# A change to a kernel

A Trainium2 kernel in raw Bass. Each change is traced through the code before it is run; then its result is given, and at the end why.

## The inputs

From the reference program:

~~~python
kernel_name = 'mk_vit_tower_d1_tok_img512_r4_1a7c7f'
~~~

The reference program's inputs, by name, type and shape:

~~~text
x: float32 [32, 1, 128, 128]
L0_tok_W1_w: float32 [128, 256]
L0_tok_W1_b: float32 [128]
L0_tok_W1_sw: float32 [128, 256]
L0_tok_W1_sb: float32 [128]
L0_tok_W2_w: float32 [128, 256]
L0_tok_W2_b: float32 [128]
L0_tok_W2_sw: float32 [128, 256]
L0_tok_W2_sb: float32 [128]
L0_tok_W3_w: float32 [128, 128]
L0_tok_W3_b: float32 [128]
L0_tok_eps_in1: float32 [256]
L0_tok_eps_out1: float32 [128]
L0_tok_eps_in2: float32 [256]
L0_tok_eps_out2: float32 [128]
L0_attn_kernel: float32 [24, 128, 64]
L0_attn_head_kernel: float32 [512, 128]
L0_ffn_ln_g: float32 [128]
L0_ffn_ln_b: float32 [128]
L0_ffn_w_r: float32 [8, 128]
L0_ffn_b_r: float32 [8]
L0_ffn_W1: float32 [8, 128, 512]
L0_ffn_b1: float32 [8, 512]
L0_ffn_W2: float32 [8, 512, 128]
L0_ffn_b2: float32 [8, 128]
~~~

## The kernel

This version passes the check below. Parts that the changes do not touch are left out, as marked.

~~~python
from contextlib import ExitStack
import concourse.bass as bass
from concourse import mybir
F32 = mybir.dt.float32
BF16 = mybir.dt.bfloat16
I32 = mybir.dt.int32
U32 = mybir.dt.uint32
ALU = mybir.AluOpType
ACT = mybir.ActivationFunctionType
AX_X = mybir.AxisListType.X
P = 128
IMAGES, SIDE, PATCH = 32, 128, 16
L = (SIDE // PATCH) ** 2
D = 128
PIX = PATCH * PATCH
NTOK = IMAGES * L
HEADS, HD = 8, 64
PAIRS = HEADS // 2
EXPERTS, HID = 8, 512
FC = HID // P
GROUP = 256
GROUPS = NTOK // GROUP
TILES = GROUP // P
IPG = GROUP // L
IPT = P // L
BANK = 512
EPS = 1e-5
ROWLEN = D + 1
EXPERT_TILE = 256
TAIL = 2 * GROUP + EXPERT_TILE
REGION = NTOK + TAIL
IDLE_ROWS = EXPERTS * REGION
TAIL_ROWS = EXPERTS * TAIL
C_IDENT = 0
C_UPPER = C_IDENT + P
C_POS = C_UPPER + P
C_IOTA = C_POS + D
C_EBASE = C_IOTA + TILES * EXPERTS
C_DEST = C_EBASE + TILES * EXPERTS
C_STEP = C_DEST + 2 * TILES
C_FULL = C_STEP + EXPERTS
C_BASE = C_FULL + EXPERTS
C_LOWER = C_BASE + EXPERTS
C_TAIL = C_LOWER + EXPERTS * EXPERTS
TAIL_R = TAIL // P
C_END = C_TAIL + EXPERTS * TAIL_R
T_W = 0
T_SW = T_W + 2 * 2 * P
T_EI = T_SW + 2 * 2 * P
T_VEC = T_EI + 4
T_W3 = T_VEC + 6
T_ROUTER = T_W3 + P
T_B1 = T_ROUTER + EXPERTS
T_END = T_B1 + EXPERTS * FC
R_EO = 0
R_B3 = R_EO + 2 * P
R_G = R_B3 + D
R_B = R_G + D
R_BR = R_B + D
R_B2 = R_BR + EXPERTS
R_END = R_B2 + EXPERTS * D
def constants():
# ... lines 63 to 73 left out
    c[:, C_IOTA:C_EBASE] = np.tile(np.arange(EXPERTS), TILES)
    c[:, C_EBASE:C_DEST] = np.tile(np.arange(EXPERTS) * REGION, TILES)
# ... lines 76 to 86 left out
def vit_tower(nc, patches, small, rows, attn, E_W1, E_W2, consts, out):
    rows_dram = nc.dram_tensor("expert_rows", [IDLE_ROWS + EXPERTS * EXPERT_TILE, ROWLEN], F32, kind="Internal").ap()
    mixed_dram = nc.dram_tensor("chosen_rows", [2 * NTOK + TAIL_ROWS, D], F32, kind="Internal").ap()
    ctx = ExitStack()
    with ctx:
        def sb(name, shape, dt=F32):
            return ctx.enter_context(nc.sbuf_tensor(name, shape, dt))
        def sem(name):
            return ctx.enter_context(nc.semaphore(name))
# ... lines 96 to 189 left out
        cnt = sb("cnt", [P, 2, EXPERTS])
        over = sb("over", [P, EXPERTS, EXPERTS])
        steps = sb("steps", [P, 2, EXPERTS])
        before = sb("before", [P, EXPERTS, EXPERTS])
# ... lines 194 to 196 left out
        work = [sb(f"work{n}", [P, 3, EXPERTS], I32) for n in range(2)]
        fill = sb("fill", [P, EXPERTS], I32)
        ring = sb("ring", [P, 2, 2, ROWLEN])
        xe = [sb(f"xe{h}", [P, ROWLEN]) for h in range(2)]
        xeT = sb("xeT", [P, EXPERT_TILE])
        hid = sb("hid", [P, FC, EXPERT_TILE])
        idx_next = sb("idx_next", [P, 2], U32)
        idx_now = [sb(f"idx_now{h}", [P, 1], U32) for h in range(2)]
# ... lines 205 to 207 left out
        ps = ctx.enter_context(nc.psum_tensor("ps", [P, 8, BANK], F32))
        S_BANK, V_BANK, PT_BANK, O_BANK, Z_BANK, N_BANK = 0, 2, 3, 4, 5, 7
        VALUES_BANKS = (V_BANK, O_BANK)
        ROUTER_BANK, ROWS_BANK = PT_BANK, S_BANK + 1
        HID_BANKS = (0, 1, 5, 6)
        names = """cst_in small_in rows_in attn_in x_in0 x_in1 x_in2 ew_in noise_a noise_step w_noise
            bias_ready posb bf_ready run0 tail_ready qkT_p qkTs
            embed_p gpre_ready up_ready clip_ready exp_ready num_ready den_ready log_ready rec_ready fac_step
            gu_ready gnu_ready mT_ready w3_p ln1_step ln1_ln ln1_guess xn_ready xnT_p xnT_ready
            z_p z_out s_p v_p vs_ready soft_max soft_sub soft_sum soft_rec e_ready prob_ready pt_p probT_ready pv_p
            o_ready wo_p h1_ready hh_ready hy_ready ln2_step ln2_ln ln2_guess send_step send_ready hft_p hfT_ready
            lg_p route_step gate_exp gate_step rank_p slot_ready scattered
            full_p full_step rest_p rest_step work_ready tail_out idle_out fill_p fill_step xe_in ring_free xe_ready xet_p xeT_ready hid_p
            hid_ready y_p ye_ready idx_step idx_ready0 idx_ready1 y_out0 y_out1 fin_in0 fin_in1 fin_in2 fin_in3 mix_step out_done passed""".split()
        s = {n: sem(n) for n in names}
        def wait(eng, name, g, per=1, k=0):
            if isinstance(g, int) and g < 0:
                return
            eng.wait_ge(s[name], g * per + k + 1)
        LN1, LN2, ROUTE = 9, 11, 16
        def entry(eng, n, what, lo, hi):
            return eng.value_load(work[n // EXPERTS][0:1, what, n % EXPERTS:n % EXPERTS + 1], min_val=lo, max_val=hi)
        def end_of(eng, n):
            if n % EXPERTS == 0:
                eng.wait_ge(s["work_ready"], n // EXPERTS + 1)
            return entry(eng, n, 0, 1, 6 * EXPERTS)
        def expert_steps(eng, step, between):
            first, end = 0, end_of(eng, 0)
            for n in range(2 * EXPERTS):
                after = []
                def load(n=n, after=after):
                    if n + 1 < 2 * EXPERTS:
                        after.append(end_of(eng, n + 1))
                with eng.Fori(first, end) as j:
                    step(n % EXPERTS, j, load)
                between(n)
                first, end = end, (after or [None])[0]
        def apart(eng):
            eng.sem_inc(s["passed"])
        def g_is_last(g):
            return isinstance(g, int) and g == GROUPS - 1
        FIRST_STEP, LOOP_FROM, LOOP_TO, LAST_STEP = -3, 2, GROUPS - 3, GROUPS - 1
        def rows_at(g):
            return N_BANK if g_is_last(g) else ROWS_BANK
        def router_at(g, col, width):
            bank, base = (N_BANK, GROUP) if g_is_last(g) else (ROUTER_BANK, 0)
            return ps[:, bank, base + col:base + col + width]
        def has(g):
            return not isinstance(g, int) or 0 <= g < GROUPS
        def all_steps(eng, step):
            for g in range(FIRST_STEP, LOOP_FROM):
                step(g)
            with eng.Fori(LOOP_FROM, LOOP_TO) as g:
                step(g)
            for g in range(LOOP_TO, LAST_STEP + 1):
                step(g)
        def h_at(g):
            return h_all[:, g, :, :] if isinstance(g, int) else \
                h_all[:].rearrange("p g i d -> p (g i) d")[:, bass.ds(g * TILES, TILES), :]
        def h_tile(g, i):
            return h_all[:, g, i, :] if isinstance(g, int) else \
                h_all[:].rearrange("p g i d -> p (g i d)")[:, bass.ds(g * (TILES * D) + i * D, D)]
        def ring_at(j):
            return ring[:].rearrange("p j h c -> p (j h) c")[:, bass.ds((j % 2) * 2, 2), :]
        def z_src(q):
            return ps[:, Z_BANK + (q + 1) % 2, :].rearrange("p (h b t) -> p h b t", h=2, b=IPG)
        def z_dst(q):
            return zs[:, :, 2 * q:2 * q + 2, :].rearrange("p b h t -> p h b t")
        block = ctx.enter_context(nc.Block())
        @block.sync
        def _(sp):
            sp.dma_start(sm[:], small).then_inc(s["small_in"], 16)
            sp.dma_start(row[:], rows.partition_broadcast(P)).then_inc(s["rows_in"], 16)
            sp.dma_start(at[:].rearrange("p a b c -> p (a b c)"), attn).then_inc(s["attn_in"], 16)
            sp.wait_ge(s["x_in2"], 16)
            sp.dma_start(ew1[:].rearrange("p e f -> p (e f)"), E_W1).then_inc(s["ew_in"], 16)
            sp.dma_start(ew2[:].rearrange("p e c d -> p (e c d)"), E_W2).then_inc(s["ew_in"], 16)
            sp.wait_ge(s["tail_ready"], 2)
            sp.dma_start(rows_dram[IDLE_ROWS:IDLE_ROWS + EXPERT_TILE, :].rearrange("(p r) c -> p r c", p=P),
                         tail[:, 0, 0:EXPERT_TILE // P, :]).then_inc(s["idle_out"], 16)
            sp.wait_ge(s["fill_step"], 1)
            for e in range(EXPERTS):
                n = sp.value_load(fill[0:1, e:e + 1], min_val=0, max_val=NTOK)
                dst = rows_dram[bass.ds(n + e * REGION, TAIL), :]
                sp.dma_start(dst.rearrange("(p r) c -> p r c", r=TAIL_R), tail[:, e, :, :])\
                    .then_inc(s["tail_out"], 16)
            def load_step(j, at_row):
                sp.wait_ge(s["ring_free"], j + 1)
                apart(sp)
                sp.dma_start(ring_at(j), rows_dram[bass.ds(at_row, EXPERT_TILE), :].rearrange("(h p) c -> p h c", p=P))\
                    .then_inc(s["xe_in"], 16)
                sp.wait_ge(s["xe_in"], (j + 1) * 16)
                apart(sp)
            total = 0
            sp.wait_ge(s["idle_out"], 16)
            sp.wait_ge(s["work_ready"], 1)
            for n in range(2 * EXPERTS):
                if n % EXPERTS == 0:
                    sp.wait_ge(s["scattered"], 16 * (GROUPS - 1 + n // EXPERTS) * 2 * TILES)
                if n == EXPERTS:
                    sp.wait_ge(s["work_ready"], 2)
                first_row = entry(sp, n, 2, 0, IDLE_ROWS)
                c = entry(sp, n, 1, 1, EXPERTS)
                with sp.Fori(0, c) as i:
                    load_step(i + total, i * EXPERT_TILE + first_row)
                total = entry(sp, n, 0, 1, 6 * EXPERTS)
            load_step(total, 0)
            load_step(total + 1, 0)
            for h in range(2):
                sp.wait_ge(s[f"y_out{h}"], (total + 1) * 16)
            ncol = 4
            mv_ = mixed_dram[0:2 * NTOK, :].rearrange("(k t p) d -> k p t d", k=2, p=P)
            for q in range(NTOK // P // ncol):
                cols = slice(ncol * q, ncol * q + ncol)
                sp.dma_start(first[:, cols, :], mv_[0][:, cols, :]).then_inc(s[f"fin_in{q}"], 16)
                sp.dma_start(second[:, cols, :], mv_[1][:, cols, :]).then_inc(s[f"fin_in{q}"], 16)
            ov = out.rearrange("a l d -> (a l) d").rearrange("(t p) d -> p t d", p=P)
            for q in range(NTOK // P // ncol):
                cols = slice(ncol * q, ncol * q + ncol)
                sp.wait_ge(s["mix_step"], 8 * (q + 1))
                sp.dma_start(ov[:, cols, :], first[:, cols, :]).then_inc(s["out_done"], 16)
            sp.wait_ge(s["out_done"], 16 * (NTOK // P // ncol))
        @block.gpsimd
        def _(pool):
# ... lines 332 to 341 left out
            def probabilities(g, i):
                wait(pool, "e_ready", g, TILES, i)
                wait(pool, "soft_rec", g, TILES, i)
                wait(pool, "pt_p", g - 1, TILES, i)
                pool.tensor_tensor(prob[:, i, :, :], sx[:, i, :, :],
                                   srec[:, i, :].unsqueeze(2).broadcast_to([P, HEADS, L]), ALU.mult)\
                    .then_inc(s["prob_ready"], 1)
            def rows_to_send(g):
                wait(pool, "hh_ready", g, TILES, 1)
                pool.tensor_tensor(hg[:], hh[:], g_row.unsqueeze(1).broadcast_to([P, TILES, D]), ALU.mult)\
                    .then_inc(s["send_step"], 1)
                if not (isinstance(g, int) and g == 0):
                    pool.wait_ge(s["scattered"], g * (32 * TILES))
                wait(pool, "hft_p", g - 1)
                pool.wait_ge(s["send_step"], g * 4 + 1)
                apart(pool)
                for k in range(2):
                    pool.tensor_copy(send[k][:, :, D], dest[:, k, :]).then_inc(s["send_step"], 1)
                pool.wait_ge(s["send_step"], g * 4 + 2)
                pool.tensor_tensor(send[0][:, :, 0:D], hg[:], b_row.unsqueeze(1).broadcast_to([P, TILES, D]),
                                   ALU.add).then_inc(s["send_ready"], 1)
                pool.wait_ge(s["send_step"], g * 4 + 4)
                apart(pool)
                pool.tensor_scalar(dest[:], dest[:], float(GROUP), None, ALU.add).then_inc(s["send_step"], 1)
            def scatter(g):
                wait(pool, "slot_ready", g)
                wait(pool, "send_ready", g, 2, 1)
                pool.wait_ge(s["send_step"], g * 4 + 5)
                apart(pool)
                if isinstance(g, int) and g == GROUPS - 2:
                    pool.wait_ge(s["tail_out"], 16 * EXPERTS)
                for n in range(2 * TILES):
                    scatter_tile(n)
            def scatter_tile(n):
                k, i = n // TILES, n % TILES
                pool.indirect_dma_start(rows_dram, bass.IndirectOffsetOnAxis(ap=slot[:, n:n + 1], axis=0),
                                        send[k][:, i, :], None).then_inc(s["scattered"], 16)
            def gate_times_up(g):
                wait(pool, "up_ready", g)
                wait(pool, "gnu_ready", g - 1)
                pool.tensor_tensor(gu[:], gpre[:], up[:], ALU.mult).then_inc(s["gu_ready"], 1)
            def times_numerator(g):
                wait(pool, "num_ready", g)
                wait(pool, "gu_ready", g)
                pool.tensor_tensor(gnu[:], gnum[:], gu[:], ALU.mult).then_inc(s["gnu_ready"], 1)
            def step(g):
                if has(g):
                    probabilities(g, 0)
                if has(g + 3):
                    gate_times_up(g + 3)
                if has(g):
                    probabilities(g, 1)
                if has(g - 1):
                    rows_to_send(g - 1)
                if has(g + 3):
                    times_numerator(g + 3)
                if has(g - 1):
                    scatter(g - 1)
            all_steps(pool, step)
            rows_to_send(GROUPS - 1)
            pool.wait_ge(s["tail_ready"], 2)
            for h in range(2):
                pool.dma_start(mixed_dram[2 * NTOK + h * P:2 * NTOK + (h + 1) * P, :], tail[:, 0, 0, 0:D])\
                    .then_inc(s[f"y_out{h}"], 16)
            def results(e, j, load_end):
                for h in range(2):
                    pool.wait_ge(s["ye_ready"], j * 2 + h + 3)
                    apart(pool)
                    pool.indirect_dma_start(
                        mixed_dram, bass.IndirectOffsetOnAxis(ap=idx_now[h][:, 0:1], axis=0),
                        ye[h][:], None).then_inc(s[f"y_out{h}"], 16)
                load_end()
            def last_rows(n):
                if n == 2:
                    wait(pool, "slot_ready", GROUPS - 1)
                    wait(pool, "send_ready", GROUPS - 1, 2, 1)
                if 2 <= n < 2 + 2 * TILES:
                    scatter_tile(n - 2)
            expert_steps(pool, results, last_rows)
        @block.scalar
        def _(act):
            act.dma_start(cst[:], consts).then_inc(s["cst_in"], 16)
            for n, (a, b) in enumerate(((0, GROUP), (GROUP, 4 * GROUP), (4 * GROUP, NTOK))):
                act.dma_start(xT[:, :, a:b], patches[:, :, a:b]).then_inc(s[f"x_in{n}"], 16)
            act.preload_act_table(ACT.Sqrt)
            act.wait_ge(s["small_in"], 16)
            ei_in = sm[:, T_EI:T_VEC]
# ... lines 429 to 447 left out
            def linears_out(g):
                wait(act, "embed_p", g)
                wait(act, "gu_ready", g - 1)
                act.activation(gpre[:], ps[:, Z_BANK, 0:GROUP], ACT.Identity, bias=bias_tok[:, 0:1])\
                    .then_inc(s["gpre_ready"], 1)
                act.activation(up[:], ps[:, Z_BANK, GROUP:2 * GROUP], ACT.Identity, bias=bias_tok[:, 1:2])\
                    .then_inc(s["up_ready"], 1)
            def gate_exp(g):
                wait(act, "clip_ready", g)
                act.activation(gexp[:], gclip[:], ACT.Exp).then_inc(s["exp_ready"], 1)
            def gate_guess(g):
                wait(act, "den_ready", g)
                act.activation(glog[:], gden[:], ACT.Ln).then_inc(s["log_ready"], 1)
                wait(act, "log_ready", g)
                act.activation(grec[:], glog[:], ACT.Exp, scale=-1.0).then_inc(s["rec_ready"], 1)
            def norm1(g):
                wait(act, "ln1_step", g, LN1, 5)
                act.activation(ln1[:], ve1[:], ACT.Ln).then_inc(s["ln1_ln"], 1)
                wait(act, "ln1_ln", g)
                act.activation(r1[:], ln1[:], ACT.Exp, scale=-0.5).then_inc(s["ln1_guess"], 1)
            def norm1_out(g):
                wait(act, "xnT_p", g)
                wait(act, "v_p", g - 1, TILES, 1)
                act.activation(xnT[:], ps[:, N_BANK, GROUP:2 * GROUP], ACT.Copy).then_inc(s["xnT_ready"], 1)
            def z_out(g, q):
                wait(act, "z_p", g, 4, q)
                act.activation(z_dst(q), z_src(q), ACT.Copy).then_inc(s["z_out"], 1)
            def values(g, i):
                wait(act, "v_p", g, TILES, i)
                wait(act, "pv_p", g - 1, TILES, i)
                act.activation(vs[:, i].rearrange("p b a k -> p (b a k)"), ps[:, VALUES_BANKS[i], :], ACT.Copy)\
                    .then_inc(s["vs_ready"], 1)
            def expo(g, i):
                wait(act, "soft_sub", g, TILES, i)
                act.activation(sx[:, i].rearrange("p h t -> p (h t)"), sx[:, i].rearrange("p h t -> p (h t)"),
                               ACT.Exp).then_inc(s["e_ready"], 1)
            def probs_out(g, i):
                wait(act, "pt_p", g, TILES, i)
                wait(act, "pv_p", g - 1, TILES, i)
                act.activation(probT[:, i].rearrange("p a b -> p (a b)"), ps[:, PT_BANK, :], ACT.Copy)\
                    .then_inc(s["probT_ready"], 1)
            def o_out(g, i):
                wait(act, "pv_p", g, TILES, i)
                wait(act, "wo_p", g - 1)
                act.activation(oT[:, i].rearrange("p a b -> p (a b)"), ps[:, O_BANK, :], ACT.Copy)\
                    .then_inc(s["o_ready"], 1)
            def norm2(g):
                wait(act, "ln2_step", g, LN2, 5)
                act.activation(ln2[:], ve2[:], ACT.Ln).then_inc(s["ln2_ln"], 1)
                wait(act, "ln2_ln", g)
                act.activation(r2[:], ln2[:], ACT.Exp, scale=-0.5).then_inc(s["ln2_guess"], 1)
            def norm2_out(g):
                wait(act, "ln2_step", g, LN2, 10)
                wait(act, "send_step", g - 1, 4, 1)
                apart(act)
                for i in range(TILES):
                    act.activation(hh[:, i, :], h_tile(g, i), ACT.Identity, scale=rstd2[:, 1, i:i + 1],
                                   bias=shift2[:, 1, i:i + 1]).then_inc(s["hh_ready"], 1)
            def add_norm2(g):
                wait(act, "hh_ready", g, TILES, 1)
                apart(act)
                for i in range(TILES):
                    act.activation(h_tile(g, i), h_tile(g, i), ACT.Identity, scale=grow2[:, i:i + 1],
                                   bias=shift2[:, 0, i:i + 1]).then_inc(s["hy_ready"], 1)
            def send_copy(g):
                wait(act, "send_ready", g, 2, 0)
                act.activation(send[1][:, :, 0:D], send[0][:, :, 0:D], ACT.Copy).then_inc(s["send_ready"], 1)
            def hfT_out(g):
                wait(act, "hft_p", g)
                act.activation(hfT[:].rearrange("p i t -> p (i t)"), ps[:, rows_at(g), 0:GROUP], ACT.Copy)\
                    .then_inc(s["hfT_ready"], 1)
            def step(g):
                if has(g):
                    expo(g, 0)
# ... lines 522 to 553 left out
                    z_out(g + 1, 3)
                if has(g - 1):
                    hfT_out(g - 1)
                    add_norm2(g - 1)
                if has(g):
                    o_out(g, 1)
            act.wait_ge(s["bias_ready"], 1)
            all_steps(act, step)
            norm2(GROUPS - 1)
            norm2_out(GROUPS - 1)
            add_norm2(GROUPS - 1)
            act.preload_act_table(ACT.Gelu)
            def hidden(e, j, load_end):
                for f in range(FC):
                    act.wait_ge(s["hid_p"], j * FC + f + 1)
                    act.activation(hid[:, f, :], ps[:, HID_BANKS[f], 0:EXPERT_TILE], ACT.Gelu,
                                   bias=sm[:, T_B1 + e * FC + f:T_B1 + e * FC + f + 1])\
                        .then_inc(s["hid_ready"], 1)
                load_end()
            def last_rows(n):
                if n == 0:
                    send_copy(GROUPS - 1)
                    hfT_out(GROUPS - 1)
            expert_steps(act, hidden, last_rows)
            wait(act, "route_step", GROUPS - 1, ROUTE, 3)
            act.activation(ediff[:], diff[:], ACT.Exp).then_inc(s["gate_exp"], 1)
        @block.vector
        def _(dve):
            dve.wait_ge(s["cst_in"], 16)
            dve.tensor_copy(upper[:], cst[:, C_UPPER:C_UPPER + P]).then_inc(s["bf_ready"], 1)
            dve.wait_ge(s["noise_a"], 6)
# ... lines 585 to 604 left out
            def newton(name, g, per, k, ve, r, n, to):
                dve.scalar_tensor_tensor(n, r, -0.5, r, ALU.mult, ALU.mult).then_inc(s[name], 1)
                wait(dve, name, g, per, k)
                dve.tensor_tensor(n, n, ve, ALU.mult).then_inc(s[name], 1)
                wait(dve, name, g, per, k + 1)
                dve.scalar_tensor_tensor(to, n, 1.5, r, ALU.add, ALU.mult).then_inc(s[name], 1)
                wait(dve, name, g, per, k + 2)
            def gate_clip(g):
                wait(dve, "gpre_ready", g)
                dve.tensor_scalar(gclip[:], gpre[:], 20.0, None, ALU.min).then_inc(s["clip_ready"], 1)
            def gate_fraction(g):
                wait(dve, "exp_ready", g)
                dve.scalar_tensor_tensor(gnum[:], gexp[:], 2.0, gexp[:], ALU.add, ALU.mult).then_inc(s["num_ready"], 1)
                wait(dve, "num_ready", g)
                dve.tensor_scalar(gden[:], gnum[:], 2.0, None, ALU.add).then_inc(s["den_ready"], 1)
            def gated(g):
                wait(dve, "rec_ready", g)
                dve.scalar_tensor_tensor(gleft[:], gden[:], -1.0, grec[:], ALU.mult, ALU.mult)\
                    .then_inc(s["fac_step"], 1)
                wait(dve, "fac_step", g, 2, 0)
                dve.scalar_tensor_tensor(gfac[:], gleft[:], 2.0, grec[:], ALU.add, ALU.mult)\
                    .then_inc(s["fac_step"], 1)
                wait(dve, "fac_step", g, 2, 1)
                wait(dve, "gnu_ready", g)
                wait(dve, "w3_p", g - 1)
                dve.tensor_tensor(mT[:], gfac[:], gnu[:], ALU.mult).then_inc(s["mT_ready"], 1)
            def token_norm(g):
# ... lines 632 to 645 left out
                wait(dve, "ln1_step", g, LN1, 4)
                dve.tensor_scalar(ve1[:], mv1[:, :, 1], EPS, None, ALU.add).then_inc(s["ln1_step"], 1)
            def token_norm_out(g):
                wait(dve, "ln1_guess", g)
                newton("ln1_step", g, LN1, 6, ve1[:], r1[:], n1[:], rstd1[:])
                wait(dve, "xnT_p", g - 1)
                for i in range(TILES):
                    ins = dve.tensor_scalar(xn[:, i, :], h_tile(g, i), mv1[:, i, 0:1], rstd1[:, i:i + 1],
                                            ALU.subtract, ALU.mult)
                    ins.then_inc(s["xn_ready"], 1)
# ... lines 656 to 663 left out
            def soft_b(g, i):
                wait(dve, "e_ready", g, TILES, i)
                dve.tensor_reduce(ssum[:, i, :], sx[:, i], AX_X, ALU.add).then_inc(s["soft_sum"], 1)
                wait(dve, "soft_sum", g, TILES, i)
                dve.reciprocal(srec[:, i, :], ssum[:, i, :]).then_inc(s["soft_rec"], 1)
            def residual(g):
                wait(dve, "wo_p", g)
                h = h_at(g)
                dve.tensor_tensor(h, ps[:, V_BANK, 0:GROUP].rearrange("p (i d) -> p i d", i=TILES), h, ALU.add)\
                    .then_inc(s["h1_ready"], 1)
            def norm2_a(g):
                wait(dve, "h1_ready", g)
                for i in range(TILES):
                    dve.bn_stats(st2[:, i, :], h_tile(g, i)).then_inc(s["ln2_step"], 1)
                for i in range(TILES):
                    wait(dve, "ln2_step", g, LN2, i)
                    apart(dve)
                    dve.bn_aggr(mv2[:, i, :], st2[:, i, :]).then_inc(s["ln2_step"], 1)
                wait(dve, "ln2_step", g, LN2, 3)
                dve.tensor_scalar(ve2[:, 0, :], mv2[:, :, 1], EPS, None, ALU.add).then_inc(s["ln2_step"], 1)
                wait(dve, "ln2_step", g, LN2, 4)
                dve.scalar_tensor_tensor(ve2[:, 1, :], ve2[:, 0, :], EPS, mv2[:, :, 1], ALU.mult, ALU.add)\
                    .then_inc(s["ln2_step"], 1)
            def norm2_b(g):
                wait(dve, "ln2_guess", g)
                wait(dve, "hy_ready", g - 1, TILES, 1)
                newton("ln2_step", g, LN2, 6, ve2[:], r2[:], n2[:], rstd2[:])
                dve.scalar_tensor_tensor(shift2[:], rstd2[:], -1.0, mv2[:, :, 0].unsqueeze(1).broadcast_to([P, 2, TILES]),
                                         ALU.mult, ALU.mult).then_inc(s["ln2_step"], 1)
                dve.tensor_scalar(grow2[:], rstd2[:, 0, :], 1.0, None, ALU.add).then_inc(s["ln2_step"], 1)
            def route_a(g):
                def done(k):
                    wait(dve, "route_step", g, ROUTE, k)
                wait(dve, "lg_p", g)
                dve.tensor_tensor(lg[:], router_at(g, 0, TILES * EXPERTS).rearrange("p (i e) -> p i e", i=TILES),
                                  br_row.unsqueeze(1).broadcast_to([P, TILES, EXPERTS]), ALU.add)\
                    .then_inc(s["route_step"], 1)
                done(0)
                apart(dve)
                for i in range(TILES):
                    dve.max(top[:, i, :], lg[:, i, :]).then_inc(s["route_step"], 1)
                done(2)
                dve.tensor_tensor(diff_at(g), top[:, :, 1], top[:, :, 0], ALU.subtract).then_inc(s["route_step"], 1)
                for i in range(TILES):
                    dve.max_index(topi[:, i, :], top[:, i, :], lg[:, i, :]).then_inc(s["route_step"], 1)
                done(5)
                dve.tensor_copy(topf[:], topi[:, :, 0:2]).then_inc(s["route_step"], 1)
                done(6)
                iota = cst[:, C_IOTA:C_EBASE].rearrange("p (i e) -> p i e", i=TILES)
                for k in range(2):
                    dve.tensor_tensor(onehot[:, k], iota, topf[:, :, k].unsqueeze(2).broadcast_to([P, TILES, EXPERTS]),
                                      ALU.is_equal).then_inc(s["route_step"], 1)
                wait(dve, "rank_p", g - 1)
                dve.tensor_copy(run[:, 0, :], run[:, TILES, :]).then_inc(s["route_step"], 1)
                done(8)
                dve.tensor_tensor(picks[:], onehot[:, 0], onehot[:, 1], ALU.add).then_inc(s["route_step"], 1)
                for i in range(TILES):
                    done(10 + i)
                    dve.tensor_tensor(run[:, i + 1, :], run[:, i, :], picks[:, i, :], ALU.add)\
                        .then_inc(s["route_step"], 1)
            def route_b(g):
                def done(k):
                    wait(dve, "route_step", g, ROUTE, k)
                wait(dve, "rank_p", g)
                dve.tensor_tensor(slot8[:], router_at(g, 32, TILES * EXPERTS).rearrange("p (i e) -> p i e", i=TILES),
                                  cst[:, C_EBASE:C_DEST].rearrange("p (i e) -> p i e", i=TILES), ALU.add)\
                    .then_inc(s["route_step"], 1)
                done(13)
                dve.tensor_tensor(slotk[:], onehot[:], slot8[:].unsqueeze(1).broadcast_to([P, 2, TILES, EXPERTS]),
                                  ALU.mult).then_inc(s["route_step"], 1)
                done(14)
                dve.tensor_reduce(slotf[:], slotk[:], AX_X, ALU.add).then_inc(s["route_step"], 1)
                done(15)
                if not (isinstance(g, int) and g == 0):
                    dve.wait_ge(s["scattered"], g * (32 * TILES))
                dve.tensor_copy(slot[:], slotf[:].rearrange("p k i -> p (k i)")).then_inc(s["slot_ready"], 1)
            def diff_at(g):
                return diff[:, g * TILES:(g + 1) * TILES] if isinstance(g, int) else \
                    diff[:, bass.ds(g * TILES, TILES)]
            def step(g):
# ... lines 744 to 747 left out
                if has(g - 1):
                    norm2_a(g - 1)
                if has(g):
                    soft_b(g, 1)
                if has(g + 3):
                    gate_clip(g + 3)
                if has(g - 1):
                    norm2_b(g - 1)
                if has(g + 2):
                    token_norm(g + 2)
                if has(g + 3):
                    gate_fraction(g + 3)
                if has(g + 2):
                    token_norm_out(g + 2)
                if has(g + 3):
                    gated(g + 3)
                if has(g - 1):
                    route_a(g - 1)
                if has(g):
                    residual(g)
                if has(g - 1):
                    route_b(g - 1)
                if isinstance(g, int) and g == GROUPS - 2:
                    dve.wait_ge(s["fill_p"], 1)
                    dve.tensor_copy(fill[:], router_at(g - 1, 64, EXPERTS)).then_inc(s["fill_step"], 1)
            all_steps(dve, step)
            lower = cst[:, C_LOWER:C_TAIL].rearrange("p (a b) -> p a b", a=EXPERTS)
            def by_expert(v):
                return v.unsqueeze(1).broadcast_to([P, EXPERTS, EXPERTS])
            def full_steps():
                def done(k):
                    dve.wait_ge(s["full_step"], k)
                dve.wait_ge(s["full_p"], 1)
                dve.tensor_copy(cnt[:, 0], router_at(GROUPS - 2, 64, EXPERTS)).then_inc(s["full_step"], 1)
                done(1)
                dve.tensor_tensor(over[:], cnt[:, 0].unsqueeze(2).broadcast_to([P, EXPERTS, EXPERTS]),
                                  by_expert(cst[:, C_FULL:C_BASE]), ALU.is_ge).then_inc(s["full_step"], 1)
                done(2)
                dve.tensor_reduce(steps[:, 0], over[:], AX_X, ALU.add).then_inc(s["full_step"], 1)
                done(3)
                dve.scalar_tensor_tensor(before[:], by_expert(steps[:, 0]), 1.0, lower, ALU.max, ALU.mult)\
                    .then_inc(s["full_step"], 1)
                dve.tensor_scalar(work_f[:, 0, 1, :], steps[:, 0], 1.0, None, ALU.max).then_inc(s["full_step"], 1)
                dve.scalar_tensor_tensor(rel[:], steps[:, 0], 1.0, cst[:, C_BASE:C_LOWER], ALU.min, ALU.mult)\
                    .then_inc(s["full_step"], 1)
                done(4)
                dve.tensor_reduce(work_f[:, 0, 0, :], before[:], AX_X, ALU.add).then_inc(s["full_step"], 1)
                done(6)
                dve.tensor_scalar(work_f[:, 0, 2, :], rel[:], float(IDLE_ROWS), None, ALU.add)\
                    .then_inc(s["full_step"], 1)
                done(8)
                dve.tensor_copy(work[0][:], work_f[:, 0]).then_inc(s["work_ready"], 1)
            def rest_steps():
                def done(k):
                    dve.wait_ge(s["rest_step"], k)
                dve.wait_ge(s["rest_p"], 1)
                dve.tensor_copy(cnt[:, 1], router_at(GROUPS - 1, 64, EXPERTS)).then_inc(s["rest_step"], 1)
                done(1)
                dve.tensor_tensor(over[:], cnt[:, 1].unsqueeze(2).broadcast_to([P, EXPERTS, EXPERTS]),
                                  by_expert(cst[:, C_STEP:C_FULL]), ALU.is_gt).then_inc(s["rest_step"], 1)
                done(2)
                dve.tensor_reduce(rel[:], over[:], AX_X, ALU.add).then_inc(s["rest_step"], 1)
                done(3)
                dve.tensor_tensor(steps[:, 1], rel[:], steps[:, 0], ALU.subtract).then_inc(s["rest_step"], 1)
                done(4)
                dve.scalar_tensor_tensor(before[:], by_expert(steps[:, 1]), 1.0, lower, ALU.max, ALU.mult)\
                    .then_inc(s["rest_step"], 1)
                dve.tensor_scalar(work_f[:, 1, 1, :], steps[:, 1], 1.0, None, ALU.max).then_inc(s["rest_step"], 1)
                dve.scalar_tensor_tensor(work_f[:, 1, 2, :], steps[:, 0], float(EXPERT_TILE),
                                         cst[:, C_EBASE:C_EBASE + EXPERTS], ALU.mult, ALU.add)\
                    .then_inc(s["rest_step"], 1)
                done(5)
                dve.tensor_reduce(ends[:], before[:], AX_X, ALU.add).then_inc(s["rest_step"], 1)
                done(8)
                dve.tensor_scalar(work_f[:, 1, 0, :], ends[:], work_f[:, 0, 0, EXPERTS - 1:EXPERTS], None, ALU.add)\
                    .then_inc(s["rest_step"], 1)
                done(9)
                dve.tensor_copy(work[1][:], work_f[:, 1]).then_inc(s["work_ready"], 1)
            norm2_a(GROUPS - 1)
            full_steps()
            norm2_b(GROUPS - 1)
            dve.nop().then_inc(s["ring_free"], 2)
            dve.nop().then_inc(s["ye_ready"], 2)
            def fetch(j):
                dve.wait_ge(s["xe_in"], (j + 1) * 16)
                src = ring_at(j)
                dve.tensor_copy(xe[0][:], src[:, 0, :]).then_inc(s["xe_ready"], 1)
                dve.tensor_copy(xe[1][:], src[:, 1, :]).then_inc(s["ring_free"], 1)
            def turned(j):
                dve.wait_ge(s["xet_p"], j + 1)
                dve.tensor_copy(xeT[:], ps[:, 2, 0:EXPERT_TILE]).then_inc(s["xeT_ready"], 1)
            def next_places(j):
                dve.wait_ge(s["xe_ready"], j + 1)
                dve.tensor_copy(idx_next[:, 0:1], xe[0][:, D:D + 1]).then_inc(s["idx_step"], 1)
                dve.wait_ge(s["ring_free"], j + 3)
                dve.tensor_copy(idx_next[:, 1:2], xe[1][:, D:D + 1]).then_inc(s["idx_step"], 1)
                dve.wait_ge(s["idx_step"], j * 2 + 2)
            fetch(0)
            turned(0)
            next_places(0)
            fetch(1)
            def results(e, j, load_end):
                dve.wait_ge(s["hid_p"], j * FC + FC)
                turned(j + 1)
                load_end()
                for h in range(2):
                    dve.wait_ge(s[f"y_out{h}"], j * 16 + 16)
                    dve.tensor_copy(idx_now[h][:], idx_next[:, h:h + 1]).then_inc(s[f"idx_ready{h}"], 1)
                    dve.wait_ge(s["y_p"], j * 2 + h + 1)
                    dve.tensor_tensor(ye[h][:], ps[:, 3 + h, 0:D], b2_row[:, e, :], ALU.add)\
                        .then_inc(s["ye_ready"], 1)
                for h in range(2):
                    dve.wait_ge(s[f"idx_ready{h}"], j + 1)
                next_places(j + 1)
                fetch(j + 2)
            def last_rows(n):
                if n == 1:
                    route_a(GROUPS - 1)
                if n == 2:
                    route_b(GROUPS - 1)
                    rest_steps()
            expert_steps(dve, results, last_rows)
            dve.wait_ge(s["hy_ready"], GROUPS * TILES)
            dve.wait_ge(s["gate_exp"], 1)
            dve.tensor_scalar(eone[:], ediff[:], 1.0, None, ALU.add).then_inc(s["gate_step"], 1)
            dve.wait_ge(s["gate_step"], 1)
            dve.reciprocal(gates[:, 0], eone[:]).then_inc(s["gate_step"], 1)
            dve.wait_ge(s["gate_step"], 2)
            dve.tensor_tensor(gates[:, 1], gates[:, 0], ediff[:], ALU.mult).then_inc(s["gate_step"], 1)
            dve.wait_ge(s["gate_step"], 3)
# ... lines 878 to 888 left out
        def _(pe):
# ... lines 890 to 911 left out
            def xT_at(g, k):
                return xT[:, k, g * GROUP:(g + 1) * GROUP] if isinstance(g, int) else \
                    xT[:].rearrange("p k t -> p (k t)")[:, bass.ds(g * GROUP + k * NTOK, GROUP)]
# ... lines 915 to 921 left out
            def turn_norm(g):
                for i in range(TILES):
                    wait(pe, "xn_ready", g, TILES, i)
                    last = pe.transpose(ps[:, N_BANK, GROUP + i * P:GROUP + (i + 1) * P], xn[:, i, :], ident)
                last.then_inc(s["xnT_p"], 1)
# ... lines 927 to 963 left out
            def turn_probs(g, i):
                wait(pe, "prob_ready", g, TILES, i)
                if i == 0:
                    wait(pe, "probT_ready", g - 1, TILES, 1)
                    wait(pe, "route_step", g - 2, ROUTE, 13)
                    if g_is_last(g):
                        pe.wait_ge(s["fill_step"], 1)
                else:
                    wait(pe, "probT_ready", g, TILES, 0)
# ... lines 973 to 996 left out
            def turn_rows(g):
                wait(pe, "send_ready", g, 2, 0)
                if not g_is_last(g):
                    wait(pe, "soft_sub", g + 1, TILES, 1)
                for i in range(TILES):
                    last = pe.transpose(ps[:, rows_at(g), i * P:(i + 1) * P], send[0][:, i, 0:D], ident)
                last.then_inc(s["hft_p"], 1)
            def logits(g):
                wait(pe, "hfT_ready", g)
                if not g_is_last(g):
                    wait(pe, "probT_ready", g + 1, TILES, 1)
                for i in range(TILES):
                    last = pe.matmul(router_at(g, i * EXPERTS, EXPERTS), hfT[:, i, :],
                                     wrT, start=True, stop=True)
                last.then_inc(s["lg_p"], 1)
            def ranks(g):
                wait(pe, "route_step", g, ROUTE, 12)
                if isinstance(g, int) and g == 0:
                    pe.wait_ge(s["bf_ready"], 2)
                o = router_at(g, 32, TILES * EXPERTS)
                pe.matmul(o, upper[:], picks[:].rearrange("p i e -> p (i e)"), start=True, stop=False)
                pe.matmul(o, ones[:], run[:, 0:TILES, :].rearrange("p i e -> p (i e)"), start=False, stop=True)\
                    .then_inc(s["rank_p"], 1)
            def count(g, signal):
                wait(pe, "route_step", g, ROUTE, 13)
                pe.matmul(router_at(g, 64, EXPERTS), ones[:], run[:, TILES, :], start=True, stop=True)\
                    .then_inc(s[signal], 1)
            def step(g):
# ... lines 1025 to 1051 left out
                    logits(g - 1)
                if has(g + 2):
                    turn_norm(g + 2)
                if has(g):
                    out_project(g)
                if has(g - 1):
                    ranks(g - 1)
                if isinstance(g, int) and g == GROUPS - 2:
                    count(g - 1, "fill_p")
                if g_is_last(g):
                    count(g - 1, "full_p")
            all_steps(pe, step)
            pe.wait_ge(s["ew_in"], 32)
            pe.wait_ge(s["full_step"], 1)
            wait(pe, "h1_ready", GROUPS - 1)
            def turn(j):
                pe.wait_ge(s["xe_ready"], j + 1)
                pe.transpose(ps[:, 2, 0:P], xe[0][:, 0:D], ident)
                pe.wait_ge(s["ring_free"], j + 3)
                pe.transpose(ps[:, 2, P:2 * P], xe[1][:, 0:D], ident).then_inc(s["xet_p"], 1)
            turn(0)
            def expert(e, j, load_end):
                load_end()
                pe.wait_ge(s["xeT_ready"], j + 1)
                for f in range(FC):
                    pe.matmul(ps[:, HID_BANKS[f], 0:EXPERT_TILE],
                              ew1[:, e, f * P:(f + 1) * P], xeT[:], start=True, stop=True)\
                        .then_inc(s["hid_p"], 1)
                turn(j + 1)
                for f in range(FC):
                    pe.wait_ge(s["hid_ready"], j * FC + f + 1)
                    if f == 0:
                        pe.wait_ge(s["ye_ready"], j * 2 + 2)
                    for h in range(2):
                        last = pe.matmul(ps[:, 3 + h, 0:D], hid[:, f, h * P:(h + 1) * P], ew2[:, e, f, :],
                                         start=(f == 0), stop=(f == FC - 1))
                        if f == FC - 1:
                            last.then_inc(s["y_p"], 1)
            def last_rows(n):
                if n == 0:
                    turn_rows(GROUPS - 1)
                if n == 1:
                    logits(GROUPS - 1)
                if n == 2:
                    ranks(GROUPS - 1)
                    count(GROUPS - 1, "rest_p")
            expert_steps(pe, expert, last_rows)
def _laid_out(i):
    import numpy as np
    def t(name):
        return np.asarray(i[name])
    def cols(v, n):
        return v.reshape(n, P).T
    tok, ffn = "L0_tok_", "L0_ffn_"
    patches = t("x").reshape(IMAGES, SIDE // PATCH, PATCH, SIDE // PATCH, PATCH).transpose(2, 4, 0, 1, 3)
    patches = patches.reshape(2, P, NTOK).transpose(1, 0, 2)
    def linear(w):
        return t(tok + w).T.reshape(2, P, P).transpose(1, 0, 2).reshape(P, 2 * P)
    small = np.concatenate(
        [linear("W1_w"), linear("W2_w"), linear("W1_sw"), linear("W2_sw"),
         cols(t(tok + "eps_in1"), 2), cols(t(tok + "eps_in2"), 2)]
        + [cols(t(tok + n), 1) for n in ("W1_b", "W2_b", "W1_sb", "W2_sb", "eps_out1", "eps_out2")]
        + [t(tok + "W3_w").T, t(ffn + "w_r").T, cols(t(ffn + "b1").reshape(-1), EXPERTS * FC)], axis=1)
    rows = np.concatenate([t(tok + "eps_out1"), t(tok + "eps_out2"), t(tok + "W3_b"), t(ffn + "ln_g"),
                           t(ffn + "ln_b"), t(ffn + "b_r"), t(ffn + "b2").reshape(-1)])
    k = t("L0_attn_kernel").reshape(PAIRS, 2, 3, D, HD)
    q_and_k = [k[:, :, n].transpose(1, 3, 0, 2).reshape(P, PAIRS * D) for n in range(2)]
    v = k[:, :, 2].transpose(2, 1, 0, 3).reshape(D, HEADS * HD)
    wo = t("L0_attn_head_kernel").reshape(PAIRS, P, D).transpose(1, 0, 2).reshape(P, PAIRS * D)
    attn = np.concatenate(q_and_k + [v, wo], axis=1)
    w1 = t(ffn + "W1").transpose(1, 0, 2).reshape(D, EXPERTS * HID)
    w2 = t(ffn + "W2").reshape(EXPERTS, FC, P, D).transpose(2, 0, 1, 3).reshape(P, EXPERTS * FC * D)
    return {"patches": patches, "small": small, "rows": rows, "attn": attn, "w1": w1, "w2": w2,
            "constants": constants()}
def kernel(**inputs):
# ... lines 1127 to 1132 left out
    for name, a in _laid_out(inputs).items():
        a = _np.ascontiguousarray(a)
        arrays[f"in_{name}_dram"] = a
        args.append(nc.dram_tensor(f"in_{name}_dram", a.shape, _mybir.dt.from_np(a.dtype), kind="ExternalInput").ap())
    args.append(nc.dram_tensor("out_0_dram", (IMAGES, L, D), F32, kind="ExternalOutput").ap())
# ... lines 1138 to 1141 left out
~~~

## The check

Each version is built for the chip and then run in the instruction-level simulator with its race detector on. The run must end, and the outputs must be finite and agree with the reference within bounds. A version can fail by a data race, a semaphore race, a deadlock, NaN or inf, wrong values, a read of memory that it has not written, or a refusal by the build. The simulator fills memory that was never written with NaN and refuses most reads of bytes that still belong to an earlier tile.

## Change 1, to the kernel above

~~~diff
--- before.py
+++ after.py
@@ -217,7 +217,7 @@
             z_p z_out s_p v_p vs_ready soft_max soft_sub soft_sum soft_rec e_ready prob_ready pt_p probT_ready pv_p
             o_ready wo_p h1_ready hh_ready hy_ready ln2_step ln2_ln ln2_guess send_step send_ready hft_p hfT_ready
             lg_p route_step gate_exp gate_step rank_p slot_ready scattered
-            full_p full_step rest_p rest_step work_ready tail_out idle_out fill_p fill_step xe_in ring_free xe_ready xet_p xeT_ready hid_p
+            full_step rest_p rest_step work_ready tail_out idle_out fill_p fill_step xe_in ring_free xe_ready xet_p xeT_ready hid_p
             hid_ready y_p ye_ready idx_step idx_ready0 idx_ready1 y_out0 y_out1 fin_in0 fin_in1 fin_in2 fin_in3 mix_step out_done passed""".split()
         s = {n: sem(n) for n in names}
         def wait(eng, name, g, per=1, k=0):
@@ -285,34 +285,41 @@
             sp.wait_ge(s["tail_ready"], 2)
             sp.dma_start(rows_dram[IDLE_ROWS:IDLE_ROWS + EXPERT_TILE, :].rearrange("(p r) c -> p r c", p=P),
                          tail[:, 0, 0:EXPERT_TILE // P, :]).then_inc(s["idle_out"], 16)
-            sp.wait_ge(s["fill_step"], 1)
+            sp.wait_ge(s["fill_step"], 2)
             for e in range(EXPERTS):
                 n = sp.value_load(fill[0:1, e:e + 1], min_val=0, max_val=NTOK)
                 dst = rows_dram[bass.ds(n + e * REGION, TAIL), :]
                 sp.dma_start(dst.rearrange("(p r) c -> p r c", r=TAIL_R), tail[:, e, :, :])\
                     .then_inc(s["tail_out"], 16)
-            def load_step(j, at_row):
+            def load_step(j, at_row, load_entries):
                 sp.wait_ge(s["ring_free"], j + 1)
                 apart(sp)
                 sp.dma_start(ring_at(j), rows_dram[bass.ds(at_row, EXPERT_TILE), :].rearrange("(h p) c -> p h c", p=P))\
                     .then_inc(s["xe_in"], 16)
+                load_entries()
                 sp.wait_ge(s["xe_in"], (j + 1) * 16)
                 apart(sp)
-            total = 0
+            def entries(n):
+                if n % EXPERTS == 0:
+                    sp.wait_ge(s["work_ready"], n // EXPERTS + 1)
+                return entry(sp, n, 2, 0, IDLE_ROWS), entry(sp, n, 1, 1, EXPERTS), entry(sp, n, 0, 1, 6 * EXPERTS)
+            total, (first_row, c, end) = 0, entries(0)
             sp.wait_ge(s["idle_out"], 16)
-            sp.wait_ge(s["work_ready"], 1)
+            sp.wait_ge(s["scattered"], 16 * (GROUPS - 2) * 2 * TILES)
             for n in range(2 * EXPERTS):
-                if n % EXPERTS == 0:
-                    sp.wait_ge(s["scattered"], 16 * (GROUPS - 1 + n // EXPERTS) * 2 * TILES)
                 if n == EXPERTS:
-                    sp.wait_ge(s["work_ready"], 2)
-                first_row = entry(sp, n, 2, 0, IDLE_ROWS)
-                c = entry(sp, n, 1, 1, EXPERTS)
+                    sp.wait_ge(s["scattered"], 16 * GROUPS * 2 * TILES)
+                after = []
+                def load_entries(n=n, after=after):
+                    if n + 1 < 2 * EXPERTS:
+                        after.extend(entries(n + 1))
                 with sp.Fori(0, c) as i:
-                    load_step(i + total, i * EXPERT_TILE + first_row)
-                total = entry(sp, n, 0, 1, 6 * EXPERTS)
-            load_step(total, 0)
-            load_step(total + 1, 0)
+                    load_step(i + total, i * EXPERT_TILE + first_row, load_entries)
+                total = end
+                if after:
+                    first_row, c, end = after
+            load_step(total, 0, lambda: None)
+            load_step(total + 1, 0, lambda: None)
             for h in range(2):
                 sp.wait_ge(s[f"y_out{h}"], (total + 1) * 16)
             ncol = 4
@@ -398,7 +405,6 @@
                 if has(g - 1):
                     scatter(g - 1)
             all_steps(pool, step)
-            rows_to_send(GROUPS - 1)
             pool.wait_ge(s["tail_ready"], 2)
             for h in range(2):
                 pool.dma_start(mixed_dram[2 * NTOK + h * P:2 * NTOK + (h + 1) * P, :], tail[:, 0, 0, 0:D])\
@@ -412,11 +418,14 @@
                         ye[h][:], None).then_inc(s[f"y_out{h}"], 16)
                 load_end()
             def last_rows(n):
-                if n == 2:
+                if n == 0:
+                    rows_to_send(GROUPS - 1)
+                if n == 3:
                     wait(pool, "slot_ready", GROUPS - 1)
                     wait(pool, "send_ready", GROUPS - 1, 2, 1)
-                if 2 <= n < 2 + 2 * TILES:
-                    scatter_tile(n - 2)
+                if n in (3, 4):
+                    for tile in range(TILES):
+                        scatter_tile((n - 3) * TILES + tile)
             expert_steps(pool, results, last_rows)
         @block.scalar
         def _(act):
@@ -560,8 +569,6 @@
             act.wait_ge(s["bias_ready"], 1)
             all_steps(act, step)
             norm2(GROUPS - 1)
-            norm2_out(GROUPS - 1)
-            add_norm2(GROUPS - 1)
             act.preload_act_table(ACT.Gelu)
             def hidden(e, j, load_end):
                 for f in range(FC):
@@ -572,6 +579,9 @@
                 load_end()
             def last_rows(n):
                 if n == 0:
+                    norm2_out(GROUPS - 1)
+                    add_norm2(GROUPS - 1)
+                if n == 1:
                     send_copy(GROUPS - 1)
                     hfT_out(GROUPS - 1)
             expert_steps(act, hidden, last_rows)
@@ -761,6 +771,8 @@
                     token_norm_out(g + 2)
                 if has(g + 3):
                     gated(g + 3)
+                if g_is_last(g):
+                    return
                 if has(g - 1):
                     route_a(g - 1)
                 if has(g):
@@ -769,17 +781,16 @@
                     route_b(g - 1)
                 if isinstance(g, int) and g == GROUPS - 2:
                     dve.wait_ge(s["fill_p"], 1)
-                    dve.tensor_copy(fill[:], router_at(g - 1, 64, EXPERTS)).then_inc(s["fill_step"], 1)
-            all_steps(dve, step)
+                    dve.tensor_copy(cnt[:, 0], router_at(g - 1, 64, EXPERTS)).then_inc(s["fill_step"], 1)
+                    dve.wait_ge(s["fill_step"], 1)
+                    dve.tensor_copy(fill[:], cnt[:, 0]).then_inc(s["fill_step"], 1)
             lower = cst[:, C_LOWER:C_TAIL].rearrange("p (a b) -> p a b", a=EXPERTS)
             def by_expert(v):
                 return v.unsqueeze(1).broadcast_to([P, EXPERTS, EXPERTS])
             def full_steps():
                 def done(k):
-                    dve.wait_ge(s["full_step"], k)
-                dve.wait_ge(s["full_p"], 1)
-                dve.tensor_copy(cnt[:, 0], router_at(GROUPS - 2, 64, EXPERTS)).then_inc(s["full_step"], 1)
-                done(1)
+                    dve.wait_ge(s["full_step"], k - 1)
+                dve.wait_ge(s["fill_step"], 1)
                 dve.tensor_tensor(over[:], cnt[:, 0].unsqueeze(2).broadcast_to([P, EXPERTS, EXPERTS]),
                                   by_expert(cst[:, C_FULL:C_BASE]), ALU.is_ge).then_inc(s["full_step"], 1)
                 done(2)
@@ -823,9 +834,6 @@
                     .then_inc(s["rest_step"], 1)
                 done(9)
                 dve.tensor_copy(work[1][:], work_f[:, 1]).then_inc(s["work_ready"], 1)
-            norm2_a(GROUPS - 1)
-            full_steps()
-            norm2_b(GROUPS - 1)
             dve.nop().then_inc(s["ring_free"], 2)
             dve.nop().then_inc(s["ye_ready"], 2)
             def fetch(j):
@@ -842,10 +850,17 @@
                 dve.wait_ge(s["ring_free"], j + 3)
                 dve.tensor_copy(idx_next[:, 1:2], xe[1][:, D:D + 1]).then_inc(s["idx_step"], 1)
                 dve.wait_ge(s["idx_step"], j * 2 + 2)
+            all_steps(dve, step)
+            route_a(GROUPS - 2)
+            full_steps()
             fetch(0)
+            residual(GROUPS - 1)
+            norm2_a(GROUPS - 1)
             turned(0)
             next_places(0)
             fetch(1)
+            route_b(GROUPS - 2)
+            norm2_b(GROUPS - 1)
             def results(e, j, load_end):
                 dve.wait_ge(s["hid_p"], j * FC + FC)
                 turned(j + 1)
@@ -861,10 +876,11 @@
                 next_places(j + 1)
                 fetch(j + 2)
             def last_rows(n):
-                if n == 1:
+                if n == 2:
                     route_a(GROUPS - 1)
-                if n == 2:
+                if n == 3:
                     route_b(GROUPS - 1)
+                if n == 4:
                     rest_steps()
             expert_steps(dve, results, last_rows)
             dve.wait_ge(s["hy_ready"], GROUPS * TILES)
@@ -1058,11 +1074,8 @@
                     ranks(g - 1)
                 if isinstance(g, int) and g == GROUPS - 2:
                     count(g - 1, "fill_p")
-                if g_is_last(g):
-                    count(g - 1, "full_p")
             all_steps(pe, step)
             pe.wait_ge(s["ew_in"], 32)
-            pe.wait_ge(s["full_step"], 1)
             wait(pe, "h1_ready", GROUPS - 1)
             def turn(j):
                 pe.wait_ge(s["xe_ready"], j + 1)
@@ -1070,6 +1083,7 @@
                 pe.wait_ge(s["ring_free"], j + 3)
                 pe.transpose(ps[:, 2, P:2 * P], xe[1][:, 0:D], ident).then_inc(s["xet_p"], 1)
             turn(0)
+            wait(pe, "route_step", GROUPS - 2, ROUTE, 13)
             def expert(e, j, load_end):
                 load_end()
                 pe.wait_ge(s["xeT_ready"], j + 1)
@@ -1088,12 +1102,13 @@
                         if f == FC - 1:
                             last.then_inc(s["y_p"], 1)
             def last_rows(n):
-                if n == 0:
+                if n == 1:
                     turn_rows(GROUPS - 1)
-                if n == 1:
+                if n == 2:
                     logits(GROUPS - 1)
-                if n == 2:
+                if n == 3:
                     ranks(GROUPS - 1)
+                if n == 4:
                     count(GROUPS - 1, "rest_p")
             expert_steps(pe, expert, last_rows)
 def _laid_out(i):
~~~

### Trace

1. Hunks in order.
 - Names: `full_p` is dropped.
 - sync: waits `fill_step` 2; `load_step` gains a callback; `entries(n)` loads three values of `work` early; first `scattered` wait becomes (GROUPS-2) groups, second stays at n == 8.
 - gpsimd: `rows_to_send(7)` goes to `last_rows(0)`; four scatters go to n = 3, 4.
 - scalar: `norm2_out(7)`, `add_norm2(7)` go to n = 0; `send_copy`, `hfT_out` to n = 1.
 - vector: step 7 returns before `route_a(6)`; `cnt[:, 0]` comes from bank 3 in step 6 and `fill` from `cnt`; `full_steps` loses one increment; nops move up; a new prologue; tail work at n = 2, 3, 4.
 - tensor: `count(6)` and the `full_step` wait go; a `route_step` wait is added; tail work shifts by one, `count(7)` by two.

2. Numbers: NTOK 2048, GROUPS 8, TILES 2. Each group scatters four DMAs, +64. Is the first phase consistent? Step 6 runs `count(5, "fill_p")`, so `cnt[:, 0]` holds n5, the rows of groups 0..5. Sync waits 16*6*4 = 384. Can group 6 help reach 384 early? `rows_to_send(6)` waits `g * (32 * TILES)` = 384 before `scatter(6)`, so only groups 0..5 can fill it. Counts and landed rows match.

3. `full_step` counts now: over 1, steps 2, before 3, work_f c 4, rel 5, ends 6, work_f base 7. `done(k)` waits k-1: 1, 2, 3, 5, 7. Each covers its producer. `fill_step`: copy to `cnt` gives 1, `wait_ge(fill_step, 1)`, copy to `fill` gives 2; sync waits 2 before `value_load(fill...)`. `full_steps` waits 1 before reading `cnt`. fp32 to I32 on VectorE within SBUF is an ordinary copy.

4. Are the tail DMAs now unordered with sync's first-phase reads? The old 448 implied `tail_out`; 384 does not. Reads cover e*REGION up to floor(n5/256)*256, at most n5, or idle rows from IDLE_ROWS. Tails cover n5 + e*REGION for 768 rows, and REGION = 2816 = 2048 + 768, so they stay in their region. Bytes are disjoint. Group 6 scatters land at or past n5 as well, after `tail_out` 128. The second phase waits 512, and `scatter(6)` had waited for `tail_out`, so the tails are ordered there. Coverage: n7 <= n5 + 512, and the last tile ends at most 255 rows later, within 768. With zero rest steps, one tile at n5 is read, also covered.

5. Does sync's early `entries(8)` deadlock? It is in the first step of n = 7, after that DMA is issued, and waits `work_ready` 2. `rest_steps` follows vector n = 4, whose last `fetch(j + 2)` needs at most the first step of n = 6 when every c is 1. That is already loaded. Tensor asks for `end_of(8)` at the start of n = 7, after its `count(7)` at n = 4. Scalar and gpsimd ask at n = 7 too. `c` is at least 1, so the loop body always loads the entries.

6. Vector prologue, for cycles. `route_a(6)` needs `lg_p` 6: logits need `rows_to_send(6)`, which precedes `scatter(6)` on gpsimd. `fetch(0)` needs sync with `work_ready` 1 (full_steps before it), `scattered` 384, `idle_out`, `ring_free` 1 (early nop). `residual(7)` needs `wo_p` 7, before `ranks(6)` on tensor. `turned(0)` needs `turn(0)`: `h1_ready` 7 is raised by residual just before, `ring_free` 3 by the second copy of `fetch(0)`. `fetch(1)` needs `ring_free` 2 only. `route_b(6)` then gives `slot_ready`, on which gpsimd's `scatter(6)` waits; nothing in the prologue before it needs that scatter. `norm2_b(7)` needs `ln2_guess` from scalar `norm2(7)`, still ahead of its expert loop, fed by `norm2_a(7)`. No cycle.

7. The removed `full_step` wait and the early `ye_ready` nop: can tensor overwrite banks 3 and 4 while read? Router reads of group 6 in bank 3 end with the slot8 add, index 13 (lg 0, max 1-2, diff 3, max_index 4-5, topf 6, onehot 7-8, run 9, picks 10, run 11-12). `wait(pe, "route_step", GROUPS - 2, ROUTE, 13)` is 110 and stands before `expert`. Scalar's read of bank 3 is covered by `probT_ready` 7 in `logits(6)`. The new `cnt` read: `turn_probs(7)` still waits `fill_step` 1, now the PSUM copy. Bank 4 is covered through `o_ready` and `wo_p`, then `h1_ready`. Bank 2: `turn(0)` waits `h1_ready` 7. Bank 1: `hfT_ready` 6 was awaited. Bank 0 and 5, 6 readers feed work that tensor has consumed; soft_a and scores are partly left out.

8. Tail of group 7. Scalar n = 0: `norm2_out(7)` waits `ln2_step` from the prologue. gpsimd n = 0: `rows_to_send(7)` waits `hh_ready`, `scattered` 448 and `hft_p` 6, all reachable. Tensor n = 1 `turn_rows(7)`, scalar n = 1 `send_copy` and `hfT_out(7)`, tensor n = 2 `logits`, vector n = 2 `route_a`, tensor n = 3 `ranks`, vector n = 3 `route_b`, tensor n = 4 `count`, vector n = 4 `rest_steps`. Each producer is at the same or an earlier n, and the same-n waits go one way. gpsimd's n = 3 waits `slot_ready` 8 and `send_ready` 16. All four scatters are issued by n = 4, and sync's 512 wait comes at n = 8. Bank 7 holds rows, logits, ranks and count, each chained by `hfT_ready`, route_step 12 and 13.

9. Buffers rewritten sooner. `run[:, TILES]` is read by `count(5)` before `fill_p`, which vector awaits before `route_a(6)`. `mv2` and `st2` of group 6 are consumed by vector in `norm2_b(6)` first; `rstd2`, `shift2`, `grow2` are protected by `hy_ready` 6. `ve2` is protected by `ln2_guess` 6. `rel` and `over` in rest_steps follow full_steps, whose readers were awaited. Scalar's Identity after the Gelu preload: the Trainium skill counts copy and identity among the fillers of every activation table set.

10. Could idle-row result scatters overlap the initial `mixed_dram` fill of the other half? `dve.wait_ge(y_out{h})` orders only the own half in step 0, and that matters only if expert 0 has no full tile. The wait lines are unchanged; the threshold moves from n6 to n5 (mean 384 rows), so an idle expert 0 is slightly likelier. The destination constants are left out. This remains a small doubt.

11. No fault follows from the printed lines. The riskiest new access is the y matmul into bank 3 against `route_b(6)`, closed by the added `route_step` 13 wait; next is the tail DMA beside first-phase loads, closed by disjoint rows. The forecast is a pass.

Verdict before the run: it passes the check (chance of passing: 83 in 100).

### Result

The version passed the check.

## Why change 1 passed

A near version deadlocked:

~~~text
DeadlockException: Deadlock detected!
simulate(): machine quiescent with 9 timeline(s) still parked — deadlock:
  Core 0: PE waits for DVE, DVE waits for PE.
  The program has branches, so an instruction said to be still to come may never run.
  Core 0: PE is stuck at I-6138 (EventSemaphore, just before kernel.py:1083): route_step (Sem165) is 109 and must be >= 110. DVE I-3900 (TensorTensor, kernel.py:738) would add 1, but comes 6 instructions after I-3890, where DVE is stuck; 18 more instructions would add to it.
[cut]
~~~

From that version to this one:

~~~diff
--- before.py
+++ after.py
@@ -1077,5 +1077,4 @@
             all_steps(pe, step)
             pe.wait_ge(s["ew_in"], 32)
-            wait(pe, "route_step", GROUPS - 2, ROUTE, 13)
             wait(pe, "h1_ready", GROUPS - 1)
             def turn(j):
@@ -1085,4 +1084,5 @@
                 pe.transpose(ps[:, 2, P:2 * P], xe[1][:, 0:D], ident).then_inc(s["xet_p"], 1)
             turn(0)
+            wait(pe, "route_step", GROUPS - 2, ROUTE, 13)
             def expert(e, j, load_end):
                 load_end()
~~~

The easiest break is the placement of the new wait on tensor. The vector prologue runs `turned(0)`, `next_places(0)`, `fetch(1)`, and only then `route_b(GROUPS - 2)`. `turned(0)` waits for `xet_p`, which tensor raises in `turn(0)`.

The rule comes from the code and the message: an in-order queue must not wait for a later result of a queue that is itself waiting for it.

In this version `turn(0)` stands before `wait(pe, "route_step", GROUPS - 2, ROUTE, 13)`. Before `turn(0)` ends, tensor therefore waits only for `ew_in`, which sync's early weight loads raise, and for `h1_ready`, `xe_ready` and `ring_free`, which vector raises before `turned(0)`. Vector can then reach the `slot8` add, which brings `route_step` to 6*16 + 14 = 110. The wait still precedes `expert`, whose y matmuls rewrite bank 3, from which that add reads.

The near version put the wait before `turn(0)`. Its message has PE at `route_step` 109, needing 110. 109 = 96 + 13 is the value after `route_a(6)`. The missing TensorTensor I-3900 is the first operation of `route_b(6)`. The 18 further adds fit as well: 2 left in `route_b(6)` and 16 for group 7. The message does not name what DVE awaits at I-3890; it is likely `xet_p` in `turned(0)`.

On a chip. No chip run of this version is shown, and a pass in the simulator leaves that open.

The trace in hindsight. The forecast was right. Steps 6 and 7 together decided it: step 6 lists what `turn(0)` needs, and step 7 shows the 110 wait guarding bank 3 before `expert`. Neither walks the cycle that this wait would form ahead of `turn(0)`, so the sharpest risk was closed only indirectly.

No step's conclusion is false. Step 9 misplaces one read: `st2` of group 6 is consumed by `bn_aggr` in `norm2_a(6)`, not in `norm2_b(6)`, which only makes it free earlier.

Step 7 leaves banks 0, 5 and 6 partly to left-out lines. Step 10 rests on destination constants that are not printed. The pass settles its doubt for these inputs in the simulator only; whether expert 0 lacked a full tile in them is not shown. The disjoint rows of step 4 agree with the clean race check.

To carry over. When a reordered prologue interleaves one engine's old tail with another engine's new loop, list both queues in order and check that each added wait stands after every operation that the producer needs to reach its increment, and still before the overwrite it guards.
